# A change to a kernel

A Trainium2 kernel in raw Bass for eight cores. Each change is traced through the code before it is run; then its result is given, and at the end why.

## The inputs

From the reference program:

~~~python
kernel_name = 'mk_seq_postln_d1_jaxref_2048_55da3d'
~~~

The reference program's inputs, by name, type and shape, before any split over the cores:

~~~text
L0_attn_hidden_states: float32 [2, 8192, 2048]
L0_attn_wq_a: float32 [1536, 2048]
L0_attn_q_norm_w: float32 [1536]
L0_attn_wq_b: float32 [3072, 1536]
L0_attn_wkv_a: float32 [576, 2048]
L0_attn_kv_norm_w: float32 [512]
L0_attn_wkv_b: float32 [4096, 512]
L0_attn_wo: float32 [2048, 2048]
L0_ffn_w_gate: int8 [2048, 8192]
L0_ffn_w_up: int8 [2048, 8192]
L0_ffn_w_down: int8 [8192, 2048]
L0_ffn_s_gate: float32 [8192]
L0_ffn_s_up: float32 [8192]
L0_ffn_s_down: float32 [2048]
~~~

## The kernel

This version passes the check below. Parts that the changes do not touch are left out, as marked.

~~~python
import contextlib
import numpy as np
import ml_dtypes
import concourse.bass as bass
import concourse.mybir as mybir
from concourse.bass_utils import run_bass_kernel_spmd
F32 = mybir.dt.float32
BF16 = mybir.dt.bfloat16
I8 = mybir.dt.int8
AF = mybir.ActivationFunctionType
ALU = mybir.AluOpType
AX = mybir.AxisListType
P = 128
B = 2
S = 8192
T = 2048
H = 2048
NH = 16
QL = 1536
KVL = 512
DN = 128
DR = 64
DV = 128
DQ = DN + DR
INTER = 8192
SCALE = float(1.0 / np.sqrt(DQ))
RMS_EPS = 1e-6
LN_EPS = 1e-5
B_OFF = 50.0
N_CORES = 8
NKS = S // P
NQT = T // P
class Tensors:
    pass
class Pool:
    def __init__(self, nc):
        self.nc = nc
        self.stack = contextlib.ExitStack()
    def sb(self, name, shape, dtype):
        return self.stack.enter_context(self.nc.sbuf_tensor(name, shape, dtype))
    def ps(self, name, shape, dtype):
        return self.stack.enter_context(self.nc.psum_tensor(name, shape, dtype))
    def free(self):
        self.stack.close()
@contextlib.contextmanager
def fresh_semaphores(nc):
    before = nc.snapshot_sems()
    yield
    nc.clear_and_free_semaphores(nc.allocated_since(before))
    nc.all_engine_barrier()
def turn(n, slots):
    return 16 * (n // slots + 1)
def declare(nc):
    d = Tensors()
    def given(name, shape, dtype):
        return nc.dram_tensor(name, shape, dtype, kind="ExternalInput").ap()
    def spilled(name, shape, dtype):
        return nc.dram_tensor(name, shape, dtype, kind="Internal").ap()
# ... lines 59 to 73 left out
    d.sd = given("sd", [1, H], F32)
    d.cosk = given("cosk", [P, NKS, 32], BF16)
    d.sink = given("sink", [P, NKS, 32], BF16)
    d.cosq = given("cosq", [P, NQT, NH, 32], F32)
    d.sinq = given("sinq", [P, NQT, NH, 32], F32)
    d.ident = given("ident", [P, P], F32)
    d.qfn = spilled("qfn_sp", [NH, P, T], BF16)
    d.qfp = spilled("qfp_sp", [NQT, DR, NH, P], BF16)
    d.ao = spilled("attn_sp", [NH, P, T], BF16)
    d.h1 = spilled("h1_sp", [NQT, P, H], F32)
    d.h1t = spilled("h1t_sp", [NQT, P, H], BF16)
    d.out = nc.dram_tensor("out", [T, H], F32, kind="ExternalOutput").ap()
    return d
def constants(nc, d, keep):
# ... lines 88 to 94 left out
    s_ident = nc.alloc_semaphore("k_ident")
    s_load = nc.alloc_semaphore("k_load")
    def pool(g):
        g.dma_start(k.ident[:], d.ident).then_inc(s_ident, 16)
        g.wait_ge(s_ident, 16)
    def sync(s):
        s.dma_start(k.sg[:], d.sg).then_inc(s_load, 16)
        s.dma_start(k.su[:], d.su).then_inc(s_load, 16)
        s.wait_ge(s_load, 32)
    def dve(v):
        v.memset(k.eps_r[:], RMS_EPS)
        v.memset(k.eps_l[:], LN_EPS)
        v.memset(k.onesr_f[:], 1.0)
# ... lines 108 to 112 left out
def stage_q_lora(nc, d, k, q_lora):
# ... lines 114 to 126 left out
    x_ld = [nc.alloc_semaphore(f"b_x_ld{i}") for i in range(3)]
    w_ld = nc.alloc_semaphore("b_w_ld")
    n_ld = nc.alloc_semaphore("b_n_ld")
    n_mm = nc.alloc_semaphore("b_n_mm")
    n_cp = nc.alloc_semaphore("b_n_cp")
    xtr = nc.alloc_semaphore("b_xtr")
    xcp = nc.alloc_semaphore("b_xcp")
    qlm = nc.alloc_semaphore("b_qlm")
    qcp = nc.alloc_semaphore("b_qcp")
    s_add = nc.alloc_semaphore("b_s_add")
    rstd = nc.alloc_semaphore("b_rstd")
    scl = nc.alloc_semaphore("b_scl")
    qtok = nc.alloc_semaphore("b_qtok")
    qtr = nc.alloc_semaphore("b_qtr")
    qev = nc.alloc_semaphore("b_qev")
    def pool(g):
        g.dma_start(wqa[:], d.wqa.rearrange("a p b -> p a b")).then_inc(w_ld, 16)
        for i in range(NQT):
            if i >= 3:
                g.wait_ge(xtr, i - 2)
            g.dma_start(xw[i % 3][:], d.xo[i * P:(i + 1) * P, :]).then_inc(x_ld[i % 3], 16)
    def sync(s):
        s.dma_start(qnw_row[:], d.qnw).then_inc(n_ld, 16)
    def pe(t):
        def x_transpose(i):
            t.wait_ge(x_ld[i % 3], turn(i, 3))
            if i >= 2:
                t.wait_ge(xcp, i - 1)
            for c in range(16):
                mm = t.transpose(trx_ps[i % 2][:, c * P:(c + 1) * P],
                                 xw[i % 3][:, c * P:(c + 1) * P], k.ident[:])
            mm.then_inc(xtr, 1)
        def q_transpose(i):
            t.wait_ge(qtok, i + 1)
            if i >= 1:
                t.wait_ge(qev, i)
            for j in range(12):
                mm = t.transpose(trb_ps[:, j * P:(j + 1) * P],
                                 qltok[i % 2][:, j * P:(j + 1) * P], k.ident[:])
            mm.then_inc(qtr, 1)
        t.wait_ge(n_ld, 16)
        for seg in range(3):
            if seg >= 1:
                t.wait_ge(n_cp, seg)
            t.matmul(ql_ps[0][:], k.onesr_f[:], qnw_row[0:1, seg * 512:(seg + 1) * 512],
                     start=True, stop=True).then_inc(n_mm, 1)
        t.wait_ge(w_ld, 16)
        x_transpose(0)
# ... lines 175 to 193 left out
    def act(sc):
        for i in range(NQT):
            for seg in range(3):
                n = 3 * i + seg
                sc.wait_ge(qlm, n + 1)
                if i >= 2 and seg == 0:
                    sc.wait_ge(qtok, i - 1)
                if i >= 1 and seg == 0:
                    sc.wait_ge(scl, i)
                sc.copy(qltmp[i % 2][:, seg * 512:(seg + 1) * 512], ql_ps[n % 2][:])
                if n >= 1:
                    sc.wait_ge(qcp, n)
                sc.activation(sqj[:], ql_ps[n % 2][:], AF.Square,
                              accum_out=stat[:, seg:seg + 1]).then_inc(qcp, 1)
            sc.wait_ge(qcp, 3 * i + 3)
            sc.activation(stat[:, 3:4], stat[:, 0:1], AF.Identity,
                          bias=stat[:, 1:2]).then_inc(s_add, 1)
            sc.wait_ge(s_add, 3 * i + 1)
            sc.activation(stat[:, 4:5], stat[:, 3:4], AF.Identity,
                          bias=stat[:, 2:3]).then_inc(s_add, 1)
            sc.wait_ge(s_add, 3 * i + 2)
            sc.activation(stat[:, 5:6], stat[:, 4:5], AF.Ln,
                          bias=k.eps_r[:, 0:1], scale=1.0 / QL).then_inc(s_add, 1)
            sc.wait_ge(s_add, 3 * i + 3)
            sc.activation(stat[:, 6:7], stat[:, 5:6], AF.Exp, scale=-0.5).then_inc(rstd, 1)
    def dve(v):
        def x_copy(i):
            v.wait_ge(xtr, i + 1)
            if i >= 3:
                v.wait_ge(qlm, 3 * (i - 2))
            v.tensor_copy(xT[i % 3][:],
                          trx_ps[i % 2].ap().rearrange("p (c f) -> p c f", c=16)).then_inc(xcp, 1)
        def q_copy(i):
            v.wait_ge(qtr, i + 1)
            v.tensor_copy(q_lora[:, :, i * P:(i + 1) * P],
                          trb_ps.ap().rearrange("p (j f) -> p j f", j=12)).then_inc(qev, 1)
# ... lines 230 to 257 left out
def stage_q_heads(nc, d, k, q_lora):
# ... lines 259 to 265 left out
    sinq = [m.sb(f"sinq{i}", [P, NH, 32], F32) for i in range(2)]
    rope = [m.sb(f"p_rope{i}", [P, NH, 32], F32) for i in range(4)]
    qn_ps = [m.ps(f"qn_ps{i}", [P, 512], F32) for i in range(2)]
    qp_ps = [m.ps(f"qp_ps{i}", [P, NH * DR], F32) for i in range(2)]
    trp_ps = m.ps("trp_ps", [DR, NH * P], BF16)
    wp_ld = nc.alloc_semaphore("p_wp_ld")
    wn_ld = [nc.alloc_semaphore(f"p_wn_ld{i}") for i in range(2)]
    tab_ld = [nc.alloc_semaphore(f"p_tab_ld{i}") for i in range(2)]
    qn_st = [nc.alloc_semaphore(f"p_qn_st{i}") for i in range(2)]
    qp_st = [nc.alloc_semaphore(f"p_qp_st{i}") for i in range(2)]
    qnm = nc.alloc_semaphore("p_qnm")
    qne = nc.alloc_semaphore("p_qne")
    qpm = nc.alloc_semaphore("p_qpm")
    r_a = nc.alloc_semaphore("p_r_a")
    r_b = nc.alloc_semaphore("p_r_b")
    r_c = nc.alloc_semaphore("p_r_c")
    ptr = nc.alloc_semaphore("p_ptr")
    pev = nc.alloc_semaphore("p_pev")
    def pool(g):
        g.dma_start(wqbp[:], d.wqbp).then_inc(wp_ld, 16)
        for h in range(NH):
            if h >= 2:
                g.wait_ge(qnm, 4 * (h - 1))
            g.dma_start(wqbn[h % 2][:], d.wqbn[h]).then_inc(wn_ld[h % 2], 16)
    def sync(s):
        for h in range(NH):
            s.wait_ge(qne, 4 * (h + 1))
            s.dma_start(d.qfn[h], qfnb[h % 2][:]).then_inc(qn_st[h % 2], 16)
        s.dma_start(cosq[0][:], d.cosq[:, 0, :, :]).then_inc(tab_ld[0], 16)
        s.dma_start(sinq[0][:], d.sinq[:, 0, :, :]).then_inc(tab_ld[0], 16)
        for i in range(NQT):
# ... lines 297 to 302 left out
            s.wait_ge(pev, i + 1)
            s.dma_start(d.qfp[i], qfpst[i % 2].ap().rearrange(
                "p (nh f) -> p nh f", nh=NH)).then_inc(qp_st[i % 2], 16)
        for b in range(2):
# ... lines 307 to 338 left out
    def act(sc):
        for h in range(NH):
            if h >= 2:
                sc.wait_ge(qn_st[h % 2], turn(h - 2, 2))
            for w in range(4):
                n = 4 * h + w
                sc.wait_ge(qnm, n + 1)
                sc.copy(qfnb[h % 2][:, w * 512:(w + 1) * 512], qn_ps[n % 2][:]).then_inc(qne, 1)
    def dve(v):
        for i in range(NQT):
# ... lines 349 to 356 left out
            cos, sin = cosq[i % 2][:], sinq[i % 2][:]
            v.tensor_tensor(rope[0][:], pe_in[:, :, 0, :], cos, ALU.mult)
            v.tensor_tensor(rope[1][:], pe_in[:, :, 1, :], sin, ALU.mult).then_inc(r_a, 1)
            v.tensor_tensor(rope[2][:], pe_in[:, :, 0, :], sin, ALU.mult)
            v.tensor_tensor(rope[3][:], pe_in[:, :, 1, :], cos, ALU.mult).then_inc(r_b, 1)
            v.wait_ge(r_a, i + 1)
            v.tensor_sub(q_out[:, :, 0, :], rope[0][:], rope[1][:])
            v.wait_ge(r_b, i + 1)
            v.tensor_add(q_out[:, :, 1, :], rope[2][:], rope[3][:]).then_inc(r_c, 1)
            v.wait_ge(ptr, i + 1)
            if i >= 2:
# ... lines 368 to 376 left out
def stage_kv(nc, d, k, kv_c, k_pe):
# ... lines 378 to 380 left out
    wkva = m.sb("wkva_sb", [P, 16, 576], BF16)
    cosk = m.sb("cosk_sb", [P, NKS, 32], BF16)
    sink = m.sb("sink_sb", [P, NKS, 32], BF16)
    xw = [m.sb(f"xw{i}", [P, H], BF16) for i in range(3)]
    xT = [m.sb(f"xT{i}", [P, 16, P], BF16) for i in range(3)]
    kvtok = [m.sb(f"kvtok{i}", [P, KVL], BF16) for i in range(2)]
    kpet = [m.sb(f"kpet{i}", [P, DR], BF16) for i in range(2)]
    tmpf = m.sb("tmpf", [P, KVL], F32)
    rope = [m.sb(f"rope{i}", [P, 32], F32) for i in range(4)]
    stat = m.sb("stat", [P, 4], F32)
    sqj = m.sb("sqj", [P, 512], BF16)
    kv_ps = [m.ps(f"kv_ps{i}", [P, 576], F32) for i in range(2)]
    tr_ps = [m.ps(f"tr_ps{i}", [P, 2048], BF16) for i in range(2)]
    x_ld = [nc.alloc_semaphore(f"a_x_ld{i}") for i in range(3)]
    w_ld = nc.alloc_semaphore("a_w_ld")
    n_ld = nc.alloc_semaphore("a_n_ld")
    n_mm = nc.alloc_semaphore("a_n_mm")
    n_cp = nc.alloc_semaphore("a_n_cp")
    xtr = nc.alloc_semaphore("a_xtr")
    xcp = nc.alloc_semaphore("a_xcp")
    ttr = nc.alloc_semaphore("a_ttr")
    tcp = nc.alloc_semaphore("a_tcp")
    kvm = nc.alloc_semaphore("a_kvm")
    sqd = nc.alloc_semaphore("a_sqd")
    lnd = nc.alloc_semaphore("a_lnd")
    rstd = nc.alloc_semaphore("a_rstd")
    scl = nc.alloc_semaphore("a_scl")
    r_b = nc.alloc_semaphore("a_r_b")
    tok = nc.alloc_semaphore("a_tok")
    order = [("x", 0), ("x", 1)]
    for i in range(NKS):
        if i + 2 < NKS:
            order.append(("x", i + 2))
        if i >= 1:
            order.append(("t", i - 1))
    order.append(("t", NKS - 1))
    place = {what: n for n, what in enumerate(order)}
    def pool(g):
        g.dma_start(wkva[:], d.wkva.rearrange("a p b -> p a b")).then_inc(w_ld, 16)
        for i in range(NKS):
            if i >= 3:
                g.wait_ge(xtr, i - 2)
            g.dma_start(xw[i % 3][:], d.xf[i * P:(i + 1) * P, :]).then_inc(x_ld[i % 3], 16)
    def sync(s):
        s.dma_start(cosk[:], d.cosk).then_inc(n_ld, 16)
        s.dma_start(sink[:], d.sink).then_inc(n_ld, 16)
        s.dma_start(kvw_row[:], d.kvnw).then_inc(n_ld, 16)
    def pe(t):
        def half_free(n):
            if n >= 2:
                kind, i = order[n - 2]
                t.wait_ge(xcp if kind == "x" else tcp, i + 1)
        def x_transpose(i):
            n = place["x", i]
            t.wait_ge(x_ld[i % 3], turn(i, 3))
            half_free(n)
            for c in range(16):
                mm = t.transpose(tr_ps[n % 2][:, c * P:(c + 1) * P],
                                 xw[i % 3][:, c * P:(c + 1) * P], k.ident[:])
            mm.then_inc(xtr, 1)
        def kv_transpose(i):
            n = place["t", i]
            t.wait_ge(tok, i + 1)
            half_free(n)
            for j in range(4):
                t.transpose(tr_ps[n % 2][:, j * P:(j + 1) * P],
                            kvtok[i % 2][:, j * P:(j + 1) * P], k.ident[:])
            t.transpose(tr_ps[n % 2][0:DR, 4 * P:5 * P], kpet[i % 2][:],
                        k.ident[:]).then_inc(ttr, 1)
        t.wait_ge(n_ld, 48)
        t.matmul(kv_ps[0][:, 0:512], k.onesr_f[:], kvw_row[0:1, :],
                 start=True, stop=True).then_inc(n_mm, 1)
        t.wait_ge(w_ld, 16)
        x_transpose(0)
        x_transpose(1)
        for i in range(NKS):
            if i + 2 < NKS:
                x_transpose(i + 2)
            t.wait_ge(xcp, i + 1)
            if i == 0:
                t.wait_ge(n_cp, 1)
            if i >= 2:
                t.wait_ge(sqd, i - 1)
                t.wait_ge(r_b, i - 1)
            for c in range(16):
                t.matmul(kv_ps[i % 2][:, 0:512], xT[i % 3][:, c, :], wkva[:, c, 0:512],
                         start=(c == 0), stop=(c == 15))
            for c in range(16):
                mm = t.matmul(kv_ps[i % 2][:, 512:576], xT[i % 3][:, c, :],
                              wkva[:, c, 512:576], start=(c == 0), stop=(c == 15))
            mm.then_inc(kvm, 1)
            if i >= 1:
                kv_transpose(i - 1)
        kv_transpose(NKS - 1)
    def act(sc):
        def x_copy(i):
            sc.wait_ge(xtr, i + 1)
            if i >= 3:
                sc.wait_ge(kvm, i - 2)
            sc.copy(xT[i % 3][:], tr_ps[place["x", i] % 2].ap().rearrange(
                "p (c f) -> p c f", c=16)).then_inc(xcp, 1)
        x_copy(0)
        x_copy(1)
        for i in range(NKS):
            if i + 2 < NKS:
                x_copy(i + 2)
            sc.wait_ge(kvm, i + 1)
            if i >= 1:
                sc.wait_ge(scl, i)
            sc.activation(sqj[:], kv_ps[i % 2][:, 0:512], AF.Square,
                          accum_out=stat[:, 0:1]).then_inc(sqd, 1)
            sc.wait_ge(sqd, i + 1)
            sc.activation(stat[:, 1:2], stat[:, 0:1], AF.Ln,
                          bias=k.eps_r[:, 0:1], scale=1.0 / KVL).then_inc(lnd, 1)
            sc.wait_ge(lnd, i + 1)
            sc.activation(stat[:, 2:3], stat[:, 1:2], AF.Exp, scale=-0.5).then_inc(rstd, 1)
    def dve(v):
        def kv_copy(i):
            half = tr_ps[place["t", i] % 2]
            at = i * P
            v.wait_ge(ttr, i + 1)
            v.tensor_copy(kv_c[:, :, at:at + P],
                          half.ap()[:, 0:512].rearrange("p (j f) -> p j f", j=4))
            v.tensor_copy(k_pe[0:DR, at:at + P], half.ap()[0:DR, 4 * P:5 * P])
            v.tensor_copy(k_pe[DR:P, at:at + P], half.ap()[0:DR, 4 * P:5 * P]).then_inc(tcp, 1)
        v.wait_ge(n_mm, 1)
        v.tensor_copy(kvw_bc[:], kv_ps[0][:, 0:512]).then_inc(n_cp, 1)
        for i in range(NKS):
            if i >= 1:
                kv_copy(i - 1)
            v.wait_ge(rstd, i + 1)
            if i == 0:
                v.wait_ge(n_ld, 48)
                v.wait_ge(n_cp, 1)
            if i >= 1:
                v.wait_ge(tok, i)
            if i >= 2:
                v.wait_ge(ttr, i - 1)
            v.tensor_scalar(tmpf[:], kv_ps[i % 2][:, 0:512], stat[:, 2:3], None,
                            ALU.mult).then_inc(scl, 1)
            pe_in = kv_ps[i % 2].ap()[:, 512:576].rearrange("p (d two) -> p two d", two=2)
            k_out = kpet[i % 2].ap().rearrange("p (d two) -> p two d", two=2)
            cos, sin = cosk[:, i, :], sink[:, i, :]
            v.tensor_tensor(rope[0][:], pe_in[:, 0, :], cos, ALU.mult)
            v.tensor_tensor(rope[1][:], pe_in[:, 1, :], sin, ALU.mult)
            v.tensor_tensor(rope[2][:], pe_in[:, 0, :], sin, ALU.mult)
            v.tensor_tensor(rope[3][:], pe_in[:, 1, :], cos, ALU.mult).then_inc(r_b, 1)
            v.wait_ge(scl, i + 1)
            v.tensor_tensor(kvtok[i % 2][:], tmpf[:], kvw_bc[:], ALU.mult)
            v.wait_ge(r_b, i + 1)
            v.tensor_sub(k_out[:, 0, :], rope[0][:], rope[1][:])
            v.tensor_add(k_out[:, 1, :], rope[2][:], rope[3][:]).then_inc(tok, 1)
        kv_copy(NKS - 1)
    pool(nc.gpsimd)
    sync(nc.sync)
    pe(nc.tensor)
    act(nc.scalar)
    dve(nc.vector)
    nc.all_engine_barrier()
    m.free()
BEHIND = {
    2: (("kf", 0), ("kf", 1)),
    6: (("sum", 1),),
    18: (("kf", 2), ("kf", 3)),
    34: (("nk", 0), ("kf", 4), ("kf", 5)),
    50: (("kf", 6), ("kf", 7)),
    66: (("vv", 0), ("vv", 1)),
    70: (("sum", 0),),
    82: (("nk", 1), ("vv", 2), ("vv", 3)),
    98: (("nq", 0), ("vv", 4), ("vv", 5)),
    114: (("row", 0), ("vv", 6), ("vv", 7)),
    122: (("bias", 0),),
}
AHEAD = (
    ("np", 0), ("np", 1), ("kf", 0), ("kf", 1), ("kf", 2), ("kf", 3), ("nk", 0),
    ("kf", 4), ("kf", 5), ("kf", 6), ("kf", 7), ("nk", 1), ("vv", 0), ("vv", 1), ("vv", 2),
    ("vv", 3), ("nq", 0), ("vv", 4), ("vv", 5), ("row", 0), ("vv", 6), ("vv", 7), ("bias", 0),
)
NST = 2 * NKS
RING = 3
def tasks_behind(h, n):
    out = []
    for kind, i in BEHIND.get(n, ()):
        if kind == "sum":
            if i == 0 or h >= 1:
                out.append((kind, h - i, i))
        elif h + 1 < NH:
            out.append((kind, h + 1, i))
    return out
def ring_turns():
    uses = [(kind, 0, i) for kind, i in AHEAD]
    for h in range(NH):
        for n in range(NST):
            uses.append(("s", h, n))
            uses += tasks_behind(h, n)
    uses.append(("sum", NH - 1, 1))
    return {use: r for r, use in enumerate(uses)}
def stage_attention(nc, d, k, kv_c, k_pe):
    HF = T // 2
    m = Pool(nc)
    kf = [m.sb(f"kf{i}", [P, S], BF16) for i in range(2)]
    vt = [m.sb(f"V{i}", [P, NKS, DV], BF16) for i in range(2)]
    qfn = [m.sb(f"qfn{i}", [P, T], BF16) for i in range(2)]
    qfp = [m.sb(f"qfp{i}", [P, T], BF16) for i in range(2)]
    at = m.sb("at_sb", [P, 6, HF], BF16)
    lac = m.sb("lac_sb", [P, 2 * HF], F32)
    lsum = m.sb("lsum_sb", [P, HF], F32)
    avs = m.sb("avs_sb", [P, HF], F32)
    aob = [m.sb(f"aob{i}", [P, HF], BF16) for i in range(2)]
    wkvb = [m.sb(f"wkvb{i}", [P, 4, 256], BF16) for i in range(2)]
    sq = m.sb("sq_sb", [P, 8 * 512], BF16)
    ident_f = m.sb("c_ident_f", [P, P], F32)
    ones_p = m.sb("c_ones_p", [P, P], F32)
    ones_c = m.sb("c_ones_c", [P, 32], BF16)
    kpm = m.sb("kpm_sb", [P, 4], F32)
    mst = m.sb("mst_sb", [P, 4], F32)
    mx = m.sb("mx_sb", [1, 8], F32)
    bias = m.sb("bias_sb", [P, 2], F32)
    scp = [m.ps(f"scp{i}", [P, HF], F32) for i in range(RING)]
    avp = m.ps("avp", [P, HF], F32)
    c_ld = nc.alloc_semaphore("c_c_ld")
    c_set = nc.alloc_semaphore("c_c_set")
    w_ld = [nc.alloc_semaphore(f"c_w_ld{i}") for i in range(2)]
    q_ld = [nc.alloc_semaphore(f"c_q_ld{i}") for i in range(2)]
    o_st = [nc.alloc_semaphore(f"c_o_st{i}") for i in range(2)]
    full = nc.alloc_semaphore("c_full")
    free = [nc.alloc_semaphore(f"c_free{i}") for i in range(RING)]
    sqd = nc.alloc_semaphore("c_sqd")
    mxd = nc.alloc_semaphore("c_mxd")
    rtd = nc.alloc_semaphore("c_rtd")
    lad = nc.alloc_semaphore("c_lad")
    avm = nc.alloc_semaphore("c_avm")
    aod = nc.alloc_semaphore("c_aod")
    rcd = nc.alloc_semaphore("c_rcd")
    aom = nc.alloc_semaphore("c_aom")
    ring = ring_turns()
    def bank(use):
        return scp[ring[use] % RING]
    def written(use):
        return ring[use] + 1
    def emptied(use):
        return free[ring[use] % RING], ring[use] // RING + 1
    def squared(h, i):
        return 2 + 9 * h + i + 1
    def added(g):
        ps, ks = divmod(g, NKS)
        return 32 * ps + max(ks // 2 - 1, 0) + 1
    def pool(g):
        for h in range(NH):
            if h >= 2:
                g.wait_ge(full, written(("vv", h - 2, 7)))
            g.dma_start(wkvb[h % 2][:], d.wkvb[h]).then_inc(w_ld[h % 2], 16)
    def sync(s):
        def q_load(h):
            b = h % 2
            if h >= 2:
                s.wait_ge(full, written(("s", h - 2, NST - 1)))
            s.dma_start(qfn[b][:], d.qfn[h]).then_inc(q_ld[b], 16)
            s.dma_start(qfp[b].ap()[0:DR].rearrange("p (n f) -> p n f", f=P),
                        d.qfp[:, :, h, :].rearrange("n p f -> p n f")).then_inc(q_ld[b], 16)
            s.dma_start(qfp[b].ap()[DR:P].rearrange("p (n f) -> p n f", f=P),
                        d.qfp[:, :, h, :].rearrange("n p f -> p n f")).then_inc(q_ld[b], 16)
        def o_store(h, qh):
            s.wait_ge(aom, 2 * h + qh + 1)
            s.dma_start(d.ao[h][:, qh * HF:(qh + 1) * HF], aob[qh][:]).then_inc(o_st[qh], 16)
        s.dma_start(ident_f[:], d.ident).then_inc(c_ld, 16)
        q_load(0)
        q_load(1)
        for h in range(NH):
            if h >= 1:
                o_store(h - 1, 1)
            if h >= 1 and h + 1 < NH:
                q_load(h + 1)
            o_store(h, 0)
        o_store(NH - 1, 1)
        for b in range(2):
            s.wait_ge(o_st[b], 16 * NH)
    def pe(t):
        def room(use):
            r = ring[use]
            if r >= RING:
                t.wait_ge(free[r % RING], r // RING)
        def key_part(h, i):
            room(("kf", h, i))
            if i == 0:
                t.wait_ge(w_ld[h % 2], turn(h, 2))
            for half in range(2):
                at0 = i * 1024 + half * 512
                for c in range(4):
                    mm = t.matmul(bank(("kf", h, i))[:, half * 512:(half + 1) * 512],
                                  wkvb[h % 2][:, c, 0:DN], kv_c[:, c, at0:at0 + 512],
                                  start=(c == 0), stop=(c == 3))
            mm.then_inc(full, 1)
        def value_part(h, i):
            room(("vv", h, i))
            for sl in range(8):
                at0 = (i * 8 + sl) * P
                for c in range(4):
                    mm = t.matmul(bank(("vv", h, i))[:, sl * P:(sl + 1) * P],
                                  kv_c[:, c, at0:at0 + P], wkvb[h % 2][:, c, DN:256],
                                  start=(c == 0), stop=(c == 3))
            mm.then_inc(full, 1)
        def norms_rope(i):
            room(("np", 0, i))
            t.wait_ge(c_set, 1)
            t.wait_ge(sqd, i + 1)
            for half in range(2):
                for g in range(4):
                    at0 = (half * 4 + g) * 512
                    mm = t.matmul(bank(("np", 0, i))[32 * g:32 * g + 32, half * 512:(half + 1) * 512],
                                  ones_c[0:DR, :], sq[0:DR, at0:at0 + 512],
                                  start=True, stop=True, tile_position=(0, 32 * g))
            mm.then_inc(full, 1)
        def norms_keys(h, i):
            room(("nk", h, i))
            t.wait_ge(sqd, squared(h, 4 * i + 3))
            for half in range(2):
                for g in range(4):
                    at0 = (half * 4 + g) * 512
                    mm = t.matmul(bank(("nk", h, i))[32 * g:32 * g + 32, half * 512:(half + 1) * 512],
                                  ones_c[:], sq[:, at0:at0 + 512],
                                  start=True, stop=True, tile_position=(0, 32 * g))
            mm.then_inc(full, 1)
        def norms_queries(h):
            room(("nq", h, 0))
            t.wait_ge(sqd, squared(h, 8))
            for g in range(4):
                t.matmul(bank(("nq", h, 0))[32 * g:32 * g + 32, 0:512], ones_c[:],
                         sq[:, g * 512:(g + 1) * 512],
                         start=True, stop=False, tile_position=(0, 32 * g))
            for g in range(4):
                mm = t.matmul(bank(("nq", h, 0))[32 * g:32 * g + 32, 0:512], ones_c[0:DR, :],
                              sq[0:DR, 2048 + g * 512:2048 + (g + 1) * 512],
                              start=False, stop=True, tile_position=(0, 32 * g))
            mm.then_inc(full, 1)
        def norms_row(h):
            room(("row", h, 0))
            t.wait_ge(c_ld, 16)
            t.wait_ge(mxd, 2 * h + 1)
            t.wait_ge(*emptied(("nq", h, 0)))
            t.matmul(bank(("row", h, 0))[0:1, 0:P], mst[:, 3:4], ident_f[:], start=True, stop=True)
            t.matmul(bank(("row", h, 0))[0:1, P:2 * P], mst[:, 2:3], ident_f[:],
                     start=True, stop=True).then_inc(full, 1)
        def bound(h):
            room(("bias", h, 0))
            t.wait_ge(rtd, 2 * h + 2)
            t.matmul(bank(("bias", h, 0))[:, 0:1], k.onesr_f[:], mx[0:1, 4:5],
                     start=True, stop=True).then_inc(full, 1)
        def row_sums(h, qh):
            room(("sum", h, qh))
            t.wait_ge(lad, 32 * (2 * h + qh + 1))
            for o in (0, 512):
                mm = t.matmul(bank(("sum", h, qh))[:, o:o + 512], ones_p[:], lsum[:, o:o + 512],
                              start=True, stop=True)
            mm.then_inc(full, 1)
        def task(kind, h, i):
            if kind == "kf":
                key_part(h, i)
            elif kind == "vv":
                value_part(h, i)
            elif kind == "np":
                norms_rope(i)
            elif kind == "nk":
                norms_keys(h, i)
            elif kind == "nq":
                norms_queries(h)
            elif kind == "row":
                norms_row(h)
            elif kind == "bias":
                bound(h)
            else:
                row_sums(h, i)
        def scores(h, n):
            qh, ks = divmod(n, NKS)
            q0, b, use = qh * HF, h % 2, ("s", h, n)
            for o in (0, 512):
                t.matmul(bank(use)[:, o:o + 512], kf[b][:, ks * P:(ks + 1) * P],
                         qfn[b][:, q0 + o:q0 + o + 512], start=True, stop=False)
            t.matmul(bank(use)[:, 0:512], k_pe[0:DR, ks * P:(ks + 1) * P],
                     qfp[b][0:DR, q0:q0 + 512],
                     start=False, stop=True, tile_position=(0, 0))
            t.matmul(bank(use)[:, 512:1024], k_pe[DR:P, ks * P:(ks + 1) * P],
                     qfp[b][DR:P, q0 + 512:q0 + 1024],
                     start=False, stop=True, tile_position=(DR, 0)).then_inc(full, 1)
        def weighted(g):
            h, ks, ps = g // NST, g % NKS, g // NKS
            t.wait_ge(*emptied(("s", h, g % NST)))
            if ks == 0 and ps >= 1:
                t.wait_ge(aod, ps)
            for o in (0, 512):
                mm = t.matmul(avp[:, o:o + 512], vt[h % 2][:, ks, :], at[:, g % 6, o:o + 512],
                              start=(ks == 0), stop=(ks == NKS - 1))
            if ks == NKS - 1:
                mm.then_inc(avm, 1)
        def step(h, n):
            g = h * NST + n
            room(("s", h, n))
            scores(h, n)
            if g >= 3:
                weighted(g - 3)
        for kind, i in AHEAD:
            task(kind, 0, i)
        for h in range(NH):
            for n in range(NST):
                if n == 0:
                    t.wait_ge(q_ld[h % 2], 48 * (h // 2 + 1))
                    t.wait_ge(*emptied(("vv", h, 7)))
                step(h, n)
                for kind, to, i in tasks_behind(h, n):
                    task(kind, to, i)
        for g in range(NH * NST - 3, NH * NST):
            weighted(g)
        row_sums(NH - 1, 1)
    def act(sc):
        def evict(kind, h, i):
            use = (kind, h, i)
            sc.wait_ge(full, written(use))
            if kind == "kf":
                sc.copy(kf[h % 2][:, i * 1024:(i + 1) * 1024], bank(use)[:]).then_inc(emptied(use)[0], 1)
            else:
                sc.copy(vt[h % 2][:, i * 8:(i + 1) * 8, :], bank(use).ap().rearrange(
                    "p (sl f) -> p sl f", sl=8)).then_inc(emptied(use)[0], 1)
        def root(h):
            sc.wait_ge(mxd, 2 * h + 2)
            sc.activation(mx[:, 3:4], mx[:, 2:3], AF.Ln, scale=1.0404).then_inc(rtd, 1)
            sc.wait_ge(rtd, 2 * h + 1)
            sc.activation(mx[:, 4:5], mx[:, 3:4], AF.Exp, scale=0.5).then_inc(rtd, 1)
        def reciprocal(h, qh):
            use = ("sum", h, qh)
            ps = 2 * h + qh
            sc.wait_ge(full, written(use))
            sc.activation(lsum[:], bank(use)[:], AF.Ln).then_inc(emptied(use)[0], 1)
            sc.wait_ge(*emptied(use))
            sc.activation(lsum[:], lsum[:], AF.Exp, scale=-1.0).then_inc(rcd, 1)
        def step(h, n):
            use, g = ("s", h, n), h * NST + n
            sc.wait_ge(full, written(use))
            if n == 0:
                sc.wait_ge(*emptied(("bias", h, 0)))
            if g >= 6:
                sc.wait_ge(lad, added(g - 6))
            sc.activation(at[:, g % 6, :], bank(use)[:], AF.Exp, bias=bias[:, h % 2:h % 2 + 1],
                          scale=SCALE).then_inc(emptied(use)[0], 1)
        for kind, i in AHEAD:
            if kind in ("kf", "vv"):
                evict(kind, 0, i)
        root(0)
        for h in range(NH):
            for n in range(NST):
                step(h, n)
                for kind, to, i in tasks_behind(h, n):
                    if kind in ("kf", "vv"):
                        evict(kind, to, i)
                    elif kind == "sum":
                        reciprocal(to, i)
                if n == 119 and h + 1 < NH:
                    root(h + 1)
        reciprocal(NH - 1, 1)
    def dve(v):
        def squares_rope(i):
            if i >= 1:
                v.wait_ge(full, written(("np", 0, i - 1)))
            part = k_pe[0:DR, i * 4096:(i + 1) * 4096]
            v.tensor_tensor(sq[0:DR, :], part, part, ALU.mult).then_inc(sqd, 1)
        def squares_keys(h, i):
            v.wait_ge(*emptied(("kf", h, i)))
            if i == 0:
                v.wait_ge(full, written(("nq", h - 1, 0) if h >= 1 else ("np", 0, 1)))
            if i == 4:
                v.wait_ge(full, written(("nk", h, 0)))
            part = kf[h % 2][:, i * 1024:(i + 1) * 1024]
            v.tensor_tensor(sq[:, (i % 4) * 1024:(i % 4 + 1) * 1024], part, part,
                            ALU.mult).then_inc(sqd, 1)
        def squares_queries(h):
            v.wait_ge(full, written(("nk", h, 1)))
            v.wait_ge(q_ld[h % 2], 48 * (h // 2 + 1))
            v.tensor_tensor(sq[:, 0:T], qfn[h % 2][:], qfn[h % 2][:], ALU.mult)
            v.tensor_tensor(sq[0:DR, T:2 * T], qfp[h % 2][0:DR, :], qfp[h % 2][0:DR, :],
                            ALU.mult).then_inc(sqd, 1)
        def most_rope(i):
            use = ("np", 0, i)
            v.wait_ge(full, written(use))
            v.reduce_max(kpm[:, i:i + 1], bank(use)[:], axis=AX.X).then_inc(emptied(use)[0], 1)
        def most_keys(h, i):
            use = ("nk", h, i)
            v.wait_ge(full, written(use))
            v.reduce_max(mst[:, i:i + 1], bank(use)[:], axis=AX.X).then_inc(emptied(use)[0], 1)
            if i == 1:
                v.wait_ge(*emptied(use))
                v.scalar_tensor_tensor(mst[:, 3:4], mst[:, 0:1], mst[:, 1:2], kpm[:, 2:3],
                                       ALU.max, ALU.add).then_inc(mxd, 1)
        def most_queries(h):
            use = ("nq", h, 0)
            v.wait_ge(full, written(use))
            v.reduce_max(mst[:, 2:3], bank(use)[:, 0:512], axis=AX.X).then_inc(emptied(use)[0], 1)
        def most_row(h):
            use = ("row", h, 0)
            v.wait_ge(full, written(use))
            v.reduce_max(mx[:, 0:2], bank(use).ap()[0:1, 0:2 * P].rearrange(
                "p (two f) -> p two f", two=2), axis=AX.X).then_inc(emptied(use)[0], 1)
            v.wait_ge(*emptied(use))
            v.tensor_tensor(mx[:, 2:3], mx[:, 0:1], mx[:, 1:2], ALU.mult).then_inc(mxd, 1)
        def bound(h):
            use = ("bias", h, 0)
            v.wait_ge(full, written(use))
            v.tensor_scalar(bias[:, h % 2:h % 2 + 1], bank(use)[:, 0:1], -SCALE, B_OFF,
                            ALU.mult, ALU.add).then_inc(emptied(use)[0], 1)
        def add_pair(h, n):
            g = h * NST + n
            ps, ks = divmod(g, NKS)
            if ks == 1:
                return
            v.wait_ge(*emptied(("s", h, n)))
            pair = at.ap()[:, (g - 1) % 6:(g - 1) % 6 + 2, :].rearrange("p two f -> p (two f)")
            if ks == 3:
                first = at.ap()[:, (g - 3) % 6:(g - 3) % 6 + 2, :].rearrange("p two f -> p (two f)")
                if ps >= 1:
                    v.wait_ge(lad, 32 * ps)
                v.tensor_tensor(lac[:], first, pair, ALU.add).then_inc(lad, 1)
            else:
                v.wait_ge(lad, added(g) - 1)
                v.tensor_tensor(lac[:], lac[:], pair, ALU.add).then_inc(lad, 1)
        def close_pass(h, qh):
            ps = 2 * h + qh
            v.wait_ge(avm, ps + 1)
            if ps >= 1:
                v.wait_ge(aom, ps)
            v.tensor_copy(avs[:], avp[:]).then_inc(aod, 1)
            v.wait_ge(lad, 32 * ps + 31)
            v.tensor_tensor(lsum[:], lac[:, 0:HF], lac[:, HF:2 * HF], ALU.add).then_inc(lad, 1)
        def out_scale(h, qh):
            ps = 2 * h + qh
            v.wait_ge(rcd, ps + 1)
            v.wait_ge(aod, ps + 1)
            if h >= 1:
                v.wait_ge(o_st[qh], 16 * h)
            v.tensor_tensor(aob[qh][:], avs[:], lsum[:], ALU.mult).then_inc(aom, 1)
        v.memset(ones_p[:], 1.0)
        v.memset(ones_c[:], 1.0).then_inc(c_set, 1)
# ... lines 920 to 922 left out
        most_rope(1)
        v.wait_ge(*emptied(("np", 0, 1)))
        v.tensor_max(kpm[:, 2:3], kpm[:, 0:1], kpm[:, 1:2]).then_inc(c_set, 1)
        v.wait_ge(c_set, 2)
# ... lines 927 to 936 left out
        for h in range(NH):
            for n in range(NST):
                if n % 2:
                    add_pair(h, n)
# ... lines 941 to 944 left out
                if n == 127:
                    close_pass(h, 1)
                if n == 11 and h >= 1:
                    out_scale(h - 1, 1)
                if h + 1 < NH:
# ... lines 950 to 971 left out
def stage_out(nc, d, k):
# ... lines 973 to 983 left out
    ao_ld = [nc.alloc_semaphore(f"d_ao_ld{i}") for i in range(NH)]
    wo_ld = [nc.alloc_semaphore(f"d_wo_ld{i}") for i in range(NH)]
    x_ld = [nc.alloc_semaphore(f"d_x_ld{i}") for i in range(2)]
    h_st = [nc.alloc_semaphore(f"d_h_st{i}") for i in range(2)]
    ht_st = [nc.alloc_semaphore(f"d_ht_st{i}") for i in range(2)]
    wom = nc.alloc_semaphore("d_wom")
    res = nc.alloc_semaphore("d_res")
    ssum = nc.alloc_semaphore("d_ssum")
    ssq = nc.alloc_semaphore("d_ssq")
    mean = nc.alloc_semaphore("d_mean")
    msq = nc.alloc_semaphore("d_msq")
    cen = nc.alloc_semaphore("d_cen")
    lnd = nc.alloc_semaphore("d_lnd")
    rstd = nc.alloc_semaphore("d_rstd")
    h1d = nc.alloc_semaphore("d_h1d")
    cast = nc.alloc_semaphore("d_cast")
    htr = nc.alloc_semaphore("d_htr")
    hev = nc.alloc_semaphore("d_hev")
    def pool(g):
        for hv in range(NH):
            g.dma_start(wot[:, hv, :], d.wot[hv]).then_inc(wo_ld[hv], 16)
    def sync(s):
        def ht_store(i):
            s.wait_ge(hev, i + 1)
            s.dma_start(d.h1t[i], h1tb[i % 2][:]).then_inc(ht_st[i % 2], 16)
        for hv in range(NH):
            s.dma_start(ao[:, hv, :], d.ao[hv]).then_inc(ao_ld[hv], 16)
        s.dma_start(xo[0][:], d.xo[0:P, :]).then_inc(x_ld[0], 16)
        for i in range(NQT):
# ... lines 1013 to 1025 left out
    def pe(t):
        def transpose(i):
            t.wait_ge(cast, i + 1)
            if i >= 1:
                t.wait_ge(hev, i)
            for c in range(16):
                mm = t.transpose(trd_ps[:, c * P:(c + 1) * P],
                                 h1bf[i % 2][:, c * P:(c + 1) * P], k.ident[:])
            mm.then_inc(htr, 1)
        for i in range(NQT):
            for half in range(2):
                if i >= 1:
                    t.wait_ge(res, 2 * i + half - 1)
                for hv in range(NH):
                    if i == 0 and half == 0:
                        t.wait_ge(ao_ld[hv], 16)
                        t.wait_ge(wo_ld[hv], 16)
                    for ow in range(2):
                        o = half * 1024 + ow * 512
                        mm = t.matmul(wo_ps[half][:, ow * 512:(ow + 1) * 512],
                                      ao[:, hv, i * P:(i + 1) * P], wot[:, hv, o:o + 512],
                                      start=(hv == 0), stop=(hv == 15))
                mm.then_inc(wom, 1)
            if i >= 1:
                transpose(i - 1)
        transpose(NQT - 1)
    def act(sc):
        for i in range(NQT):
            b = i % 2
            sc.wait_ge(res, 2 * i + 2)
            if i >= 1:
                sc.wait_ge(msq, 2 * i)
                sc.wait_ge(ssq, i)
            sc.activation(sqj[:], h1b[b][:], AF.Square, accum_out=stat[:, 2:3]).then_inc(ssq, 1)
            sc.wait_ge(msq, 2 * i + 2)
            sc.activation(stat[:, 3:4], stat[:, 6:7], AF.Ln, bias=k.eps_l[:, 0:1],
                          scale=1.0 / H).then_inc(lnd, 1)
            sc.wait_ge(lnd, i + 1)
            if i >= 1:
                sc.wait_ge(h1d, i)
            sc.activation(stat[:, 4:5], stat[:, 3:4], AF.Exp, scale=-0.5).then_inc(rstd, 1)
            sc.wait_ge(h1d, i + 1)
            if i >= 2:
                sc.wait_ge(htr, i - 1)
            sc.copy(h1bf[b][:], h1b[b][:]).then_inc(cast, 1)
    def dve(v):
        def ht_copy(i):
            v.wait_ge(htr, i + 1)
            if i >= 2:
                v.wait_ge(ht_st[i % 2], turn(i - 2, 2))
            v.tensor_copy(h1tb[i % 2][:], trd_ps[:]).then_inc(hev, 1)
        for i in range(NQT):
            b = i % 2
            for half in range(2):
                v.wait_ge(wom, 2 * i + half + 1)
                if half == 0:
                    v.wait_ge(x_ld[b], turn(i, 2))
                    if i >= 2:
                        v.wait_ge(h_st[b], turn(i - 2, 2))
                        v.wait_ge(cast, i - 1)
                part = slice(half * 1024, (half + 1) * 1024)
                v.tensor_add(h1b[b][:, part], wo_ps[half][:], xo[b][:, part]).then_inc(res, 1)
            v.wait_ge(res, 2 * i + 2)
# ... lines 1089 to 1117 left out
def stage_ffn(nc, d, k):
    NTT = T // 512
# ... lines 1120 to 1136 left out
    ht_ld = [nc.alloc_semaphore(f"e_ht_ld{i}") for i in range(2)]
    gu_ld = [nc.alloc_semaphore(f"e_gu_ld{i}") for i in range(2)]
    wd_ld = [nc.alloc_semaphore(f"e_wd_ld{i}") for i in range(5)]
    hr_ld = [nc.alloc_semaphore(f"e_hr_ld{i}") for i in range(2)]
    o_st = [nc.alloc_semaphore(f"e_o_st{i}") for i in range(2)]
    sd_ld = nc.alloc_semaphore("e_sd_ld")
    sd_mm = nc.alloc_semaphore("e_sd_mm")
    sd_cp = nc.alloc_semaphore("e_sd_cp")
    gum = nc.alloc_semaphore("e_gum")
    sld = nc.alloc_semaphore("e_sld")
    fsd = nc.alloc_semaphore("e_fsd")
    dnm = nc.alloc_semaphore("e_dnm")
    scd = nc.alloc_semaphore("e_scd")
    dev = nc.alloc_semaphore("e_dev")
    ssum = nc.alloc_semaphore("e_ssum")
    mean = nc.alloc_semaphore("e_mean")
    cen = nc.alloc_semaphore("e_cen")
    ssq = nc.alloc_semaphore("e_ssq")
    lnd = nc.alloc_semaphore("e_lnd")
    rstd = nc.alloc_semaphore("e_rstd")
    outd = nc.alloc_semaphore("e_outd")
    def pool(g):
        def gu_load(it):
            iw = it % 64
            if it >= 2:
                g.wait_ge(gum, it - 1)
            g.dma_start(gw[it % 2][:], d.wg[iw]).then_inc(gu_ld[it % 2], 16)
            g.dma_start(uw[it % 2][:], d.wu[iw]).then_inc(gu_ld[it % 2], 16)
# ... lines 1165 to 1180 left out
        def ht_load(tt):
            for j in range(4):
                s.dma_start(h1t[tt % 2][:, :, j * P:(j + 1) * P],
                            d.h1t[tt * 4 + j].rearrange("p (c f) -> p c f", c=16)
                            ).then_inc(ht_ld[tt % 2], 16)
        def hr_load(pr):
            for j in range(2):
                s.dma_start(h1r[j][:], d.h1[2 * pr + j]).then_inc(hr_ld[j], 16)
# ... lines 1189 to 1207 left out
    def pe(t):
        t.wait_ge(sd_ld, 16)
        for o in range(4):
            mm = t.matmul(d_ps[o // 2][:, (o % 2) * 512:(o % 2 + 1) * 512], k.onesr_f[:],
                          sd_row[0:1, o * 512:(o + 1) * 512], start=True, stop=True)
        mm.then_inc(sd_mm, 1)
        for tt in range(NTT):
# ... lines 1215 to 1228 left out
            for sw in range(4):
                pp = sw // 2
                n_sw = tt * 4 + sw
                for g2 in range(32):
# ... lines 1233 to 1236 left out
                    if n == 0:
                        t.wait_ge(sd_cp, 1)
                    if g2 == 0 and n_sw >= 1:
                        t.wait_ge(dev, 2 * n_sw)
                    for i2 in range(2):
                        ic = g2 * 2 + i2
                        for j in range(2):
                            tok = slice((pp * 2 + j) * P, (pp * 2 + j + 1) * P)
                            t.matmul(d_ps[j][:, 0:512], fuse[:, ic, tok],
                                     wd[n % 5][:, i2, 0:512], start=(ic == 0), stop=(ic == 63))
# ... lines 1247 to 1250 left out
    def act(sc):
        for tt in range(NTT):
            for iw in range(64):
                it = tt * 64 + iw
                sc.wait_ge(gum, it + 1)
                if it >= 2:
                    sc.wait_ge(fsd, it - 1)
                sc.activation(silu[it % 2][:], g_ps[it % 2][:], AF.Silu,
                              scale=k.sg[:, iw:iw + 1]).then_inc(sld, 1)
            for n in range(tt * 4, tt * 4 + 4):
                sc.wait_ge(cen, n + 1)
                if n >= 1:
                    sc.wait_ge(ssq, n)
                    sc.wait_ge(lnd, n)
                sc.activation(sqj[:], oc[:], AF.Square, accum_out=stat[:, 2:3]).then_inc(ssq, 1)
                sc.wait_ge(ssq, n + 1)
                sc.activation(stat[:, 3:4], stat[:, 2:3], AF.Ln, bias=k.eps_l[:, 0:1],
                              scale=1.0 / H).then_inc(lnd, 1)
                sc.wait_ge(lnd, n + 1)
                if n >= 1:
                    sc.wait_ge(outd, n)
                sc.activation(stat[:, 4:5], stat[:, 3:4], AF.Exp, scale=-0.5).then_inc(rstd, 1)
    def dve(v):
# ... lines 1274 to 1277 left out
        for tt in range(NTT):
            for iw in range(64):
                it = tt * 64 + iw
                v.wait_ge(sld, it + 1)
                if iw == 0 and tt >= 1:
                    v.wait_ge(dnm, 128 * tt)
                v.scalar_tensor_tensor(fuse[:, iw, :], u_ps[it % 2][:], k.su[:, iw:iw + 1],
                                       silu[it % 2][:], ALU.mult, ALU.mult).then_inc(fsd, 1)
            for pp in range(2):
                pr = tt * 2 + pp
                for oh in range(2):
                    part = slice(oh * 1024, (oh + 1) * 1024)
                    for j in range(2):
                        n = pr * 2 + j
# ... lines 1292 to 1330 left out
def build_program():
    nc = bass.Bass("TRN2", target_bir_lowering=False)
    d = declare(nc)
    keep = Pool(nc)
# ... lines 1335 to 1341 left out
    q.free()
    kv = Pool(nc)
    kv_c = kv.sb("kv_c", [P, 4, S], BF16)
    k_pe = kv.sb("k_pe", [P, S], BF16)
    with fresh_semaphores(nc):
        stage_kv(nc, d, k, kv_c, k_pe)
    with fresh_semaphores(nc):
        stage_attention(nc, d, k, kv_c, k_pe)
    kv.free()
    with fresh_semaphores(nc):
        stage_out(nc, d, k)
# ... lines 1353 to 1404 left out
    def tile_tab(a):
        n = a.shape[0] // P
        return np.ascontiguousarray(a.reshape(n, P, 32).transpose(1, 0, 2))
    def tile_tab_rep(a):
        n = a.shape[0] // P
        r = a.reshape(n, P, 32).transpose(1, 0, 2)[:, :, None, :]
        return np.ascontiguousarray(np.broadcast_to(r, (P, n, NH, 32)))
# ... lines 1412 to 1429 left out
def kernel(**inputs):
    in_maps = _host_layouts(inputs)
    nc = build_program()
    res = run_bass_kernel_spmd(nc, in_maps, core_ids=list(range(N_CORES)))
    outs = [r["out"] for r in res.results]
    full = np.stack(outs, 0).reshape(B, S, H)
    return full.astype(np.float32)
~~~

## The check

Each version is built for the chip and then run in the instruction-level simulator with its race detector on. The run must end, and the outputs must be finite and agree with the reference within bounds. A version can fail by a data race, a semaphore race, a deadlock, NaN or inf, wrong values, a read of memory that it has not written, or a refusal by the build. The simulator fills memory that was never written with NaN and refuses most reads of bytes that still belong to an earlier tile.

## Change 1, to the kernel above

~~~diff
--- before.py
+++ after.py
@@ -765,19 +765,52 @@
         def weighted(g):
             h, ks, ps = g // NST, g % NKS, g // NKS
             t.wait_ge(*emptied(("s", h, g % NST)))
-            if ks == 0 and ps >= 1:
-                t.wait_ge(aod, ps)
             for o in (0, 512):
                 mm = t.matmul(avp[:, o:o + 512], vt[h % 2][:, ks, :], at[:, g % 6, o:o + 512],
-                              start=(ks == 0), stop=(ks == NKS - 1))
+                              start=False, stop=(ks == NKS - 1))
             if ks == NKS - 1:
                 mm.then_inc(avm, 1)
+        def half_step(h, n):
+            g = h * NST + n - 3
+            qh, ks = divmod(n, NKS)
+            x, y = qh * HF, qh * HF + 512
+            b, use = h % 2, ("s", h, n)
+            key = slice(ks * P, (ks + 1) * P)
+            hv, kv, ps = (g // NST) % 2, g % NKS, g // NKS
+            sx, sy = bank(use)[:, 0:512], bank(use)[:, 512:1024]
+            ax, ay = avp[:, 0:512], avp[:, 512:1024]
+            first, last = kv == 0, kv == NKS - 1
+            t.matmul(sx, kf[b][0:64, key], qfn[b][0:64, x:x + 512],
+                     start=True, stop=False, tile_position=(0, 0))
+            t.matmul(sy, k_pe[64:P, key], qfp[b][64:P, y:y + 512],
+                     start=True, stop=False, tile_position=(64, 0))
+            t.wait_ge(*emptied(("s", g // NST, g % NST)))
+            if first and ps >= 1:
+                t.wait_ge(aod, ps)
+            t.matmul(ax, vt[hv][0:64, kv, :], at[0:64, g % 6, 0:512],
+                     start=first, stop=False, tile_position=(0, 0))
+            t.matmul(ay, vt[hv][64:P, kv, :], at[64:P, g % 6, 512:1024],
+                     start=first, stop=False, tile_position=(64, 0))
+            t.matmul(sy, kf[b][0:64, key], qfn[b][0:64, y:y + 512],
+                     start=False, stop=False, tile_position=(0, 0))
+            t.matmul(sx, kf[b][64:P, key], qfn[b][64:P, x:x + 512],
+                     start=False, stop=False, tile_position=(64, 0))
+            t.matmul(ay, vt[hv][0:64, kv, :], at[0:64, g % 6, 512:1024],
+                     start=False, stop=last, tile_position=(0, 0))
+            mm = t.matmul(ax, vt[hv][64:P, kv, :], at[64:P, g % 6, 0:512],
+                          start=False, stop=last, tile_position=(64, 0))
+            if last:
+                mm.then_inc(avm, 1)
+            t.matmul(sx, k_pe[0:64, key], qfp[b][0:64, x:x + 512],
+                     start=False, stop=True, tile_position=(0, 0))
+            t.matmul(sy, kf[b][64:P, key], qfn[b][64:P, y:y + 512],
+                     start=False, stop=True, tile_position=(64, 0)).then_inc(full, 1)
         def step(h, n):
-            g = h * NST + n
             room(("s", h, n))
-            scores(h, n)
-            if g >= 3:
-                weighted(g - 3)
+            if h == 0 and n < 3:
+                scores(h, n)
+            else:
+                half_step(h, n)
         for kind, i in AHEAD:
             task(kind, 0, i)
         for h in range(NH):
~~~

### Trace

1. The diff, in order.
   - `weighted`: the `aod` wait is removed and `start` becomes the constant False. It touches `avp`, `vt`, `at` and `avm`.
   - New `half_step`: ten K=64 matmuls on row tiles (0,0) and (64,0). It touches `scp`, `avp`, `kf`, `k_pe`, `qfn`, `qfp`, `vt` and `at`, waits on `emptied` and `aod`, and increments `avm` and `full`.
   - `step`: `scores` runs only for h=0, n<3; every other step runs `half_step`.

2. Does `weighted` still serve a pass's first key? It is now called only in `for g in range(NH * NST - 3, NH * NST)`, so g = 2045, 2046, 2047 and ks = 61, 62, 63. None has ks 0, so neither a start nor the `aod` wait was due there. `stop` and the `avm` increment at ks=63 remain. This closes.

3. Indices. `g = h * NST + n - 3`. At h=0, n=3, g=0, kv=0, ps=0, so first is True and `aod` is skipped. At h=0, n=66, g=63, so last is True and `avm` reaches 1. At n=67, g=64, kv=0, ps=1, and `aod` is awaited at 1. At h=1, n=0, g=125, hv=0 and kv=61: head 0's values, while the score side uses b=1. At h=15, n=127, g=2044; the tail takes 2045 to 2047. Each g is consumed once.

4. Is each sum complete? Number the matmuls 1 to 10.
   - sx: 1 (key rows 0-63, start), 6 (key rows 64-127), 9 (rope rows 0-63, stop).
   - sy: 2 (rope rows 64-127, start), 5 (key rows 0-63), 10 (key rows 64-127, stop). `kv_copy` writes the rope key into both halves of `k_pe`, and `q_load` fills both halves of `qfp`, so either half serves.
   - ax: 3 (rows 0-63, start at first), 8 (rows 64-127).
   - ay: 4 (rows 64-127, start at first), 7 (rows 0-63).
   Key columns, query columns and value slices match the old ones. The sums are the same up to rounding order.

5. Start flags. `scp` is 1024 fp32 wide, two 2 KiB banks; three of them and `avp` use all eight. sx, sy, ax and ay are four different banks, each with one open group. By the Trainium skill's PSUM page, a `first_mm` clears bits over its whole bank and the quadrants it writes; each start here covers all 128 output partitions of its own bank and comes first in its group. On a later key, first is False and the bits in `avp` stay set, so 3 and 4 add. No group clears another.

6. Operand legality: each pair of operands starts at the same partition, 0 or 64, with tile position (0,0) or (64,0) and output from partition 0. The moving width is 512, one bank. `vt[hv][64:P, kv, :]` gives [64,128]. The local `kv` and `key` shadow nothing needed. Dtypes are unchanged.

7. Could two row tiles write one bank at once? The Trainium skill's PSUM page warns that different row tiles must not access one bank concurrently, and software has to keep them apart. The adjacent pairs are (1 sx, 2 sy), (3 ax, 4 ay), (5 sy, 6 sx), (7 ay, 8 ax), (9 sx, 10 sy): always two banks. Crossings are 2 to 5 in sy, 1 to 6 and 6 to 9 in sx, 5 to 10 in sy, 3 to 8 in ax and 4 to 7 in ay. For 2 to 5, matmul 5 needs row group 0, which 3 occupies for 512 columns, and 3 itself follows 1, the partner of 2. For 6 to 9, matmul 7 fills row group 0 in between. For 5 to 10, matmuls 6 and 8 occupy rows 64-127 before 10. For 4 to 7, 5 lies between on row group 0; for 3 to 8, 6 lies on rows 64-127. Across steps, 8 of one step and 3 of the next are separated by 9, 10, 1 and 2. The TensorE page has matmuls starting and ending in program order, with about 4 ns between concurrent row tiles. A 512-column matmul therefore separates same-bank writers. The separation rests on the array's occupancy, with no semaphore between 2 and 5; a strict detector could object.

8. Does moving `full` to matmul 10, after the weighted part, create a cycle? At step 67 PE waits for `emptied` of score 64, then `aod` at 1, before publishing score 67. Score 64 was published at the end of step 64, so its exponential depends on nothing later. `aod` comes from `close_pass(h, 0)`, which waits on `avm`, incremented in step 66. Its call lies in the left-out dve lines; the printed sibling sits at n=127, after `add_pair` of that key.

9. The printed wrap, by hand. DVE reaches `close_pass(0, 1)` after pair 126/127 and waits for `avm` 2, given at h=1, n=2. Step h=1, n=2 needs the exponential of g=127, whose `lad` wait is `added(121)`, already met. The exponentials for h=1, n=0 to 2 wait up to `added(124)` = 32+29+1 = 62, and DVE has made 63. `aom` for ps 1 depends on out_scale(0, 0), in the left-out lines; its printed sibling is twelve steps after the close. PE then reaches h=1, n=3, where `aod` 2 arrives without score 131. No cycle appears in the printed lines.

10. Reuse. `at[g % 6]` is rewritten at step g+6 after `full` of that score; the weighted read ends in step g+3, before `full` of g+3 on PE. `kf`, `qfn` and `qfp` are freed on `full`, whose carrier, matmul 10, follows every read of the step. `vt` of head h-1 is last read at h, n=2, long before its refill begins at n=66. `avm` sits on 8, after 7, so completion in program order covers both halves. `avp` is not overwritten before DVE copied it: 3 and 4 follow the `aod` wait.

11. Room for the score bank is still awaited in `step` before matmul 1, and ring numbering is unchanged. At n=3 of a head with two key tasks behind n=2, the bank needed is that of score n=2, released by its exponential after `full` at the end of step 2. That closes too.

12. Weighing: sums, start flags, waits and reuse hold. The riskiest access is matmul 5 into sy after row tile 64's matmul 2; it is closed by 3 and 4 standing between them on the same row groups. A bank-conflict report over unsynchronised row tiles is the residual danger. The forecast is a pass with that doubt.

Verdict before the run: it passes the check (chance of passing: 66 in 100).

### Result

The version failed with a data race.

~~~text
PsumBankConflict: PSUM bank conflict (core 0): PE WRITE(scp1) and the earlier PE WRITE(scp1) both use PSUM bank 3, partitions 0-31, and nothing orders them: the earlier instruction is PE instruction #6413 and engine PE is only synchronized with PE instructions through #6395. PSUM collision: two Tensor Engine matmuls from different row tiles (stationary operands at SBUF partitions 64 and 0, tiling mode 64x128) write the same PSUM bank quadrant (partitions 0-127 and 0-127) without ordering. The PE array runs different row tiles of one tiling mode concurrently; on trn2 this is NRT error 1004 (PSUM_COLLISION) at 4 or more fp32 columns per matmul and silently wrong sums at 1-2 columns.
Prior Instruction I-10360 :  PE Matmult out=[dt.float32@scp1_set+512:[[1024, 128], [1, 512]]] in=[dt.bfloat16@qfp0_set+131584:[[2048, 64], [1, 512]], dt.bfloat16@k_pe_set+524672:[[8192, 64], [1, 128]]] start_tensor_calc=True stop_tensor_calc=False tile_size=(64, 128) tile_position=(64, 0) 
Current Instruction I-10364 :  PE Matmult out=[dt.float32@scp1_set+512:[[1024, 128], [1, 512]]] in=[dt.bfloat16@qfn0_set+512:[[2048, 64], [1, 512]], dt.bfloat16@kf0_set+384:[[8192, 64], [1, 128]]] start_tensor_calc=False stop_tensor_calc=False tile_size=(64, 128) tile_position=(0, 0) 
~~~

## Trying a fix

Step 7 found it: matmul 2, I-10360, then matmul 5, I-10364, both into scp1+512 (h=0, n=3, turn 28), with nothing PE waited for between. Occupancy orders nothing. Every crossing step 7 lists, and the handover to the tail, needs a completion wait.

~~~diff
--- before.py
+++ after.py
@@ -614,4 +614,5 @@
     rcd = nc.alloc_semaphore("c_rcd")
     aom = nc.alloc_semaphore("c_aom")
+    mid = [nc.alloc_semaphore(f"c_mid{i}") for i in range(3)]
     ring = ring_turns()
     def bank(use):
@@ -784,5 +785,6 @@
                      start=True, stop=False, tile_position=(0, 0))
             t.matmul(sy, k_pe[64:P, key], qfp[b][64:P, y:y + 512],
-                     start=True, stop=False, tile_position=(64, 0))
+                     start=True, stop=False, tile_position=(64, 0)).then_inc(mid[0], 1)
+            t.wait_ge(full, ring[use])
             t.wait_ge(*emptied(("s", g // NST, g % NST)))
             if first and ps >= 1:
@@ -791,9 +793,11 @@
                      start=first, stop=False, tile_position=(0, 0))
             t.matmul(ay, vt[hv][64:P, kv, :], at[64:P, g % 6, 512:1024],
-                     start=first, stop=False, tile_position=(64, 0))
+                     start=first, stop=False, tile_position=(64, 0)).then_inc(mid[1], 1)
+            t.wait_ge(mid[0], g + 1)
             t.matmul(sy, kf[b][0:64, key], qfn[b][0:64, y:y + 512],
                      start=False, stop=False, tile_position=(0, 0))
             t.matmul(sx, kf[b][64:P, key], qfn[b][64:P, x:x + 512],
-                     start=False, stop=False, tile_position=(64, 0))
+                     start=False, stop=False, tile_position=(64, 0)).then_inc(mid[2], 1)
+            t.wait_ge(mid[1], g + 1)
             t.matmul(ay, vt[hv][0:64, kv, :], at[0:64, g % 6, 512:1024],
                      start=False, stop=last, tile_position=(0, 0))
@@ -802,4 +806,5 @@
             if last:
                 mm.then_inc(avm, 1)
+            t.wait_ge(mid[2], g + 1)
             t.matmul(sx, k_pe[0:64, key], qfp[b][0:64, x:x + 512],
                      start=False, stop=True, tile_position=(0, 0))
@@ -822,4 +827,5 @@
                 for kind, to, i in tasks_behind(h, n):
                     task(kind, to, i)
+        t.wait_ge(full, ring[("sum", NH - 1, 1)])
         for g in range(NH * NST - 3, NH * NST):
             weighted(g)
~~~

Completion of 2, 4 and 6 is awaited before 5, 7 and 9, and matmuls complete in order, so 1, 3 and 5 are covered too. The wait on `full` at `ring[use]` puts the previous step's 7 and 8 before 3 and 4. Each wait names a count that PE has already issued, so no cycle arises. Three semaphores are added, each counting to 2045. The residual risk is a fault hidden so far, such as tolerance or a left-out wait. Chance of passing: 86 in 100.

The patched version passed the check.

The run confirms that waits between the row tiles clear the conflict with the interleaving kept; the patched version was not run on a chip. The patch cures the fault but orders more than it needs: `t.wait_ge(full, ring[use])` holds 3 also for 9 and 10 of the step before and for any task behind that step, where 7 and 8 would do. The try's "with nothing PE waited for between" is too strong: PE waited there for `emptied`, which does not cover matmul 2. That the tail "needs a completion wait" is unproven: `weighted` is K=128, another tiling mode, and no run tested its hunk alone.

## Why change 1 failed

The deciding rule is in the message and the Trainium skill's PSUM page: different row tiles of one tiling mode need synchronization on one bank. Before the change, each bank of a score turn met one K=64 row tile after K=128 matmuls, and `avp` met K=128 alone.

Chip harm is unclear: matmuls complete in program order, two stand between this pair, and no run shows whether that spacing suffices.

The trace in hindsight. Step 7 went wrong. It cited the warning that software has to keep row tiles apart, and then let estimated array occupancy stand in for synchronization. Its own sentence, "with no semaphore between 2 and 5; a strict detector could object", held the answer. Step 12 repeated the fault: it called the access of matmul 5 "closed by 3 and 4 standing between them" and kept the conflict only as a residual doubt.

The printed code shows the gap. Between the two `sy` writes stand the `emptied` wait for score g and, at the start of a pass with ps >= 1, the `aod` wait; both cover work older than this step's writes. The crossings within a step were equally uncovered, `avp` included: 3 then 8 and 4 then 7 change row tile in one bank. Across steps, step 7 named 8 then 3 but not its twin, 7 then 4 of the next step in `ay`; the patched version's wait on `full` covers both.

Step 5's flag analysis was sound but answers a different question. The counts in steps 9 and 11 recount correctly.

To carry over. When a change splits a matmul's contraction across row tiles, check that no PSUM bank quadrant is written by two row tiles of one tiling mode without a semaphore wait that covers the completion of the earlier write, or an explicit drain, between them; matmuls standing between them are not counted by this check.
